# A change to a kernel

A Trainium2 kernel in raw Bass. Each change is traced through the code before it is run; then its result is given, and at the end why.

## The inputs

The reference program's inputs, by name, type and shape:

~~~text
x: float32 [16, 128, 128]
fside_BxSxS_0: float32 [16, 128, 128]
itok_B_0_5: int32 [16]
itok_B_0_2: int32 [16]
itok_B_0_7: int32 [16]
L0_cond_braak_embed: float32 [6, 128]
L0_attn_Wq: float32 [128, 128]
L0_attn_Wk: float32 [128, 128]
L0_attn_Wv: float32 [128, 128]
L0_attn_Wo: float32 [128, 128]
L0_cond2_Wi0: float32 [5, 128, 512]
L0_cond2_Wi1: float32 [5, 128, 512]
L0_cond2_Wo: float32 [5, 512, 128]
L0_cond2_sWi0: float32 [128, 512]
L0_cond2_sWi1: float32 [128, 512]
L0_cond2_sWo: float32 [512, 128]
L0_cond2_g0: float32 [256, 128]
L0_cond2_g1: float32 [128, 2]
L0_ffn_Wg: float32 [128, 8]
L0_ffn_bg: float32 [8]
L0_ffn_We: float32 [8, 128, 128]
L0_ffn_be: float32 [8, 128]
L1_cond_W1: float32 [128, 32]
L1_cond_b1: float32 [32]
L1_cond_v: float32 [32]
L1_attn_Wq: float32 [128, 128]
L1_attn_Wk: float32 [128, 128]
L1_attn_Wv: float32 [128, 256]
L1_attn_Wg: float32 [128, 256]
L1_attn_Wo: float32 [256, 128]
L1_attn_gn_weight: float32 [64]
L1_cond2_weight: float32 [8, 128, 128]
L1_cond2_bias: float32 [8, 128]
L1_ffn_w1: float32 [512, 128]
L1_ffn_b1: float32 [512]
L1_ffn_w2: float32 [128, 512]
L1_ffn_b2: float32 [128]
~~~

## The kernel

This version passes the check below. Parts that the changes do not touch are left out, as marked.

~~~python
from contextlib import ExitStack
import concourse.bass as bass
from concourse import mybir
F32 = mybir.dt.float32
BF16 = mybir.dt.bfloat16
F16 = mybir.dt.float16
FP8 = mybir.dt.float8e4
I32 = mybir.dt.int32
ALU = mybir.AluOpType
ACT = mybir.ActivationFunctionType
AX = mybir.AxisListType.X
P = 128
B = 16
NEG = -1.0e30
H0, DH0 = 16, 8
HQ = 4
QUARTERS = H0 // HQ
E0, FF = 5, 512
FC = FF // P
NE = 8
A1 = 32
H1, DV1 = 4, 64
VD = H1 * DV1
PAIR = 2
PAIRS = B // PAIR
def ge(eng, sem, count):
    if isinstance(count, int) and count <= 0:
        return
    eng.wait_ge(sem, count)
def apart(eng, passed):
    eng.sem_inc(passed, 1)
def row(t):
    return slice(t, t + 1) if isinstance(t, int) else bass.ds(t, 1)
def steps(eng, lag, step, ahead=0, count=B):
    head = (max(lag, 2) + 3) // 2 * 2
    last = (count - ahead) // 2 * 2
    for t in range(head):
        step(t, t % 2, t // 2)
    with eng.Fori(head // 2, last // 2) as k:
        step(2 * k, 0, k)
        step(2 * k + 1, 1, k)
    for t in range(last, count + lag):
        step(t, t % 2, t // 2)
def live(t, lag, count=B):
    return not isinstance(t, int) or 0 <= t - lag < count
def layer0_attention(nc, D, on, mask_loads):
    sb, sem, bank, xx, ident, idx, load = on.sb, on.sem, on.bank, on.xx, on.ident, on.idx, on.load
    emb = sb("emb", [P, 6, P])
    kt = sb("kt", [P, B, P])
    vs = sb("vs", [P, 2, P])
    wqk = sb("wqk", [P, 4, P])
    wv = sb("wv", [P, P])
    wo = sb("wo", [P, P])
    rope0 = sb("rope0", [P, 4, P])
    own = sb("own", [P, HQ])
    identb = sb("identb", [P, P], BF16)
    causalf = sb("causalf", [P, P])
    causal = sb("causal", [P, HQ, P], BF16)
    qts = sb("qts", [P, 2, P])
    nmc = sb("nmc", [P, 2])
    pc = sb("pc", [P, 2, P])
    sumc = sb("sumc", [P, 2])
    rc = sb("rc", [P, 2])
    pn = sb("pn", [P, 2, P])
    pts = sb("pts", [P, 2, P])
    yts = sb("yts", [P, 2, P])
    rtmp = sb("rtmp", [P, 4, P])
    qkr = sb("qkr", [P, 2, 2, P])
    kbd = sb("kbd", [P, 2, HQ, P])
    vz = sb("vz", [P, 2, H0, 32])
    nmh = sb("nmh", [P, 2, HQ])
    ph = sb("ph", [P, 2, HQ, P])
    pth = sb("pth", [P, 2, HQ, P])
    sumh = sb("sumh", [P, 2, H0])
    rh = sb("rh", [P, H0, DH0])
    rhs_ = sb("rhs", [P, H0])
    rbt = sb("rbt", [P, P])
    aot = sb("aot", [P, P])
    s_idx, s_ident, s_x, s_emb, s_wqk, s_wvo, s_rope0, s_small0 = (sem(n) for n in (
        "s_idx", "s_ident", "s_x", "s_emb", "s_wqk", "s_wvo", "s_rope0", "s_small0"))
    s_in = [sem("s_in_first"), sem("s_in_rest")]
    s_vs = [sem("s_vs0"), sem("s_vs1")]
    (a_bf, a_zero, a_qt, a_s, a_max, a_exp, a_rec, a_pn, a_ptp, a_pt, a_ytp, a_yt, a_qk, a_vp, a_v, a_rt, a_rope, a_kbd,
     a_hs, a_hm, a_he, a_ht, a_hev_d, a_hev_a, a_pv, a_rs, a_rh, a_rbp, a_rb, a_aot, a_ow, a_x) = (sem(n) for n in (
         "a_bf", "a_zero", "a_qt", "a_s", "a_max", "a_exp", "a_rec", "a_pn", "a_ptp", "a_pt", "a_ytp", "a_yt", "a_qk",
         "a_vp", "a_v", "a_rt", "a_rope", "a_kbd", "a_hs", "a_hm", "a_he", "a_ht", "a_hev_d", "a_hev_a", "a_pv", "a_rs",
         "a_rh", "a_rbp", "a_rb", "a_aot", "a_ow", "a_x"))
    FIRST = 4
    with nc.Block() as block:
        @block.sync
        def _(sp):
            sp.dma_start(idx[:, :, :], D["idx"]).then_inc(s_idx, 16)
            sp.dma_start(emb[:, :, :], D["emb"]).then_inc(s_emb, 16)
            sp.dma_start(xx[:, 1, 0:FIRST], D["xt"][:, 0:FIRST]).then_inc(s_in[0], 16)
            sp.dma_start(kt[:, 0:FIRST], D["kt"][:, 0:FIRST]).then_inc(s_in[0], 16)
            def step(t, p, k):
                ge(sp, a_ytp, t - 1)
                sp.dma_start(vs[:, p, :], D["v"][row(t)].rearrange("o t d -> (o t) d")).then_inc(s_vs[p], 16)
                if isinstance(t, int) and t == 1:
                    sp.dma_start(xx[:, 1, FIRST:B], D["xt"][:, FIRST:B]).then_inc(s_in[1], 16)
                    sp.dma_start(kt[:, FIRST:B], D["kt"][:, FIRST:B]).then_inc(s_in[1], 16)
                    sp.dma_start(xx[:, 0], D["x"]).then_inc(s_x, 16)
                if isinstance(t, int) and t == 3:
                    load.start(sp, "gated")
            steps(sp, 0, step)
            for group in ("mixture", "pooling", "retention", "quantized"):
                load.start(sp, group)
            sp.wait_ge(s_idx, 16)
            mask_loads(sp)
        @block.gpsimd
        def _(pool):
            pool.memset(vz[:, :, :, :], 0.0).then_inc(a_zero, 1)
            pool.wait_ge(s_idx, 16)
            pool.wait_ge(s_emb, 16)
            pool.wait_ge(s_small0, 32)
            pool.wait_ge(s_in[0], 32)
            def step(t, p, k):
                if isinstance(t, int) and t == 3:
                    pool.wait_ge(s_in[1], 32)
                if live(t, -1):
                    c, q = t + 1, 1 - p
                    stage = pool.value_load(idx[0:1, 0, row(c)], min_val=0, max_val=5)
                    ge(pool, a_s, c - 1)
                    apart(pool, on.passed_pool)
                    pool.tensor_tensor(qts[:, q, :], xx[:, 1, row(c), :].rearrange("p o s -> p (o s)"),
                                       emb[:, bass.ds(stage, 1), :].rearrange("p o s -> p (o s)"),
                                       ALU.add).then_inc(a_qt, 1)
                if live(t, 0):
                    ge(pool, a_rope, t + 1)
                    ge(pool, a_hs, 4 * (t - 1))
                    apart(pool, on.passed_pool)
                    for j in range(HQ):
                        ins = pool.tensor_scalar(kbd[:, p, j, :], qkr[:, p, 1, :], own[:, j:j + 1], 1.0, ALU.mult, ALU.mult)
                    ins.then_inc(a_kbd, 1)
            step(-1, 1, -1)
            steps(pool, 0, step, ahead=1)
        @block.tensor
        def _(pe):
            pe.wait_ge(s_in[0], 32)
            pe.wait_ge(s_ident, 16)
            pe.wait_ge(s_wqk, 16)
            pe.wait_ge(s_wvo, 32)
            pe.wait_ge(a_bf, 2)
            def scores(h, q, g):
                n = 4 * h + g
                b = bank[3 + g % 2]
                ge(pe, a_he, n - 1)
                if g == 0:
                    ge(pe, a_kbd, h + 1)
                pe.matmul(b, qkr[32 * g:32 * g + 32, q, 0, :], kbd[32 * g:32 * g + 32, q, :, :],
                          start=True, stop=False)
                pe.matmul(b, identb[:, :], causal[:, :, :], start=False, stop=True).then_inc(a_hs, 1)
            def turn(h, g):
                n = 4 * h + g
                b = bank[5 + g % 2]
                ge(pe, a_he, n + 1)
                ge(pe, a_hev_d if g % 2 == 0 else a_hev_a, 2 * h + g // 2)
                for j in range(HQ):
                    ins = pe.transpose(b[:, j * P:(j + 1) * P], ph[:, g % 2, j, :], ident[:, :])
                ins.then_inc(a_ht, 1)
            def weigh(h, q, g):
                ge(pe, a_hev_d if g % 2 == 0 else a_hev_a, 2 * h + g // 2 + 1)
                if g == 0:
                    ge(pe, a_v, h + 1)
                    ge(pe, a_aot, h)
                for j in range(HQ):
                    ins = pe.matmul(bank[7][32 * g:32 * g + 32, 0:P], vz[:, q, HQ * g + j, :], pth[:, g % 2, j, :],
                                    start=(j == 0), stop=(j == HQ - 1), tile_position=(0, 32 * g))
                ins.then_inc(a_pv, 1)
            def step(t, p, k):
                c, h, o = t, t - 1, t - 2
                q = 1 - p
                if isinstance(t, int) and t == 3:
                    pe.wait_ge(s_in[1], 32)
                if live(t, 1):
                    scores(h, q, 0)
                if live(t, 2):
                    turn(o, 3)
                    ge(pe, a_rh, o + 1)
                    ge(pe, a_x, o)
                    pe.transpose(bank[1][:, 0:P], rh[:, :, :].rearrange("p h d -> p (h d)"), ident[:, :]).then_inc(a_rbp, 1)
                    weigh(o, p, 2)
                if live(t, 0):
                    ge(pe, a_pt, c + 1)
                    ge(pe, s_vs[p], 16 * (k + 1))
                    pe.matmul(bank[0][:, 0:P], vs[:, p, :], pts[:, p, :], start=True, stop=True).then_inc(a_ytp, 1)
                if live(t, 1):
                    scores(h, q, 1)
# ... lines 189 to 191 left out
                if live(t, 0):
                    ge(pe, a_yt, c + 1)
                    ge(pe, a_rt, c)
                    for j in range(4):
                        ins = pe.matmul(bank[2][:, j * P:(j + 1) * P], wqk[:, j, :], yts[:, p, :], start=True, stop=True)
                    ins.then_inc(a_qk, 1)
                    pe.matmul(bank[0][:, 0:P], yts[:, p, :], wv[:, :], start=True, stop=True).then_inc(a_vp, 1)
                if live(t, 1):
                    scores(h, q, 2)
                    turn(h, 1)
                    weigh(h, q, 0)
                if live(t, -1):
                    ge(pe, a_qt, c + 2)
                    ge(pe, a_v, c + 1)
                    pe.matmul(bank[0][:, 0:P], qts[:, q, :], kt[:, row(c + 1), :], start=True, stop=True).then_inc(a_s, 1)
                if live(t, 1):
                    scores(h, q, 3)
                if live(t, 2):
                    ge(pe, a_aot, o + 1)
                    pe.matmul(bank[1][:, 0:P], aot[:, :], wo[:, :], start=True, stop=True)
                    pe.matmul(bank[1][:, P:2 * P], wo[:, :], aot[:, :], start=True, stop=True).then_inc(a_ow, 1)
                if live(t, 1):
                    turn(h, 2)
                    weigh(h, q, 1)
                if live(t, -1):
                    ge(pe, a_pn, c + 2)
                    pe.transpose(bank[0][:, 0:P], pn[:, q, :], ident[:, :]).then_inc(a_ptp, 1)
            step(-1, 1, -1)
            steps(pe, 2, step, ahead=1)
        @block.scalar
        def _(act):
            act.dma_start(ident[:, :], D["ident"]).then_inc(s_ident, 16)
            act.dma_start(wqk[:, :, :], D["wqk"]).then_inc(s_wqk, 16)
            act.dma_start(wv[:, :], D["wv"]).then_inc(s_wvo, 16)
            act.dma_start(wo[:, :], D["wo"]).then_inc(s_wvo, 16)
            act.dma_start(causalf[:, :], D["causal"]).then_inc(s_small0, 16)
            act.dma_start(own[:, :], D["own"]).then_inc(s_small0, 16)
            act.dma_start(rope0[:, :, :], D["rope0"]).then_inc(s_rope0, 16)
            act.wait_ge(a_zero, 1)
            def exps(h, q, g):
                ge(act, a_hm, 4 * h + g + 1)
                ge(act, a_ht, 4 * h + g - 1)
                if g == 0:
                    ge(act, a_rs, h - 1)
                for j in range(HQ):
                    ins = act.activation(ph[:, g % 2, j, :], bank[3 + g % 2][:, j * P:(j + 1) * P], ACT.Exp,
                                         bias=nmh[:, g % 2, j:j + 1], accum_out=sumh[:, q, HQ * g + j:HQ * g + j + 1])
                ins.then_inc(a_he, 1)
            def turned(h, g):
                ge(act, a_ht, 4 * h + g + 1)
                ge(act, a_pv, 4 * h + g - 1)
                act.activation(pth[:, g % 2, :, :], bank[5 + g % 2], ACT.Copy).then_inc(a_hev_a, 1)
            act.preload_act_table(ACT.Exp)
            def step(t, p, k):
                c, h, o = t, t - 1, t - 2
                q = 1 - p
                if live(t, 2):
                    turned(o, 3)
                if live(t, 1):
                    exps(h, q, 0)
                if live(t, 0):
                    ge(act, a_ytp, c + 1)
                    ge(act, a_vp, c - 1)
                    act.activation(yts[:, p, :], bank[0][:, 0:P], ACT.Copy).then_inc(a_yt, 1)
                if live(t, 2):
                    ge(act, a_rbp, o + 1)
                    ge(act, a_aot, o)
                    act.activation(rbt[:, :], bank[1][:, 0:P], ACT.Copy).then_inc(a_rb, 1)
                if live(t, 1):
                    exps(h, q, 1)
                if live(t, 0):
                    ge(act, a_vp, c + 1)
                    ge(act, a_pv, 4 * (c - 1))
                    for j in range(HQ):
                        ins = act.activation(vz[:, p, j:H0:HQ, DH0 * j:DH0 * (j + 1)],
                                             bank[0][:, 0:P].rearrange("p (g j d) -> p g j d", g=4, j=HQ)[:, :, j, :],
                                             ACT.Copy)
                    ins.then_inc(a_v, 1)
                if live(t, 1):
                    turned(h, 1)
                    exps(h, q, 2)
                if live(t, -1):
                    ge(act, a_max, c + 2)
                    ge(act, a_pn, c)
                    act.activation(pc[:, q, :], bank[0][:, 0:P], ACT.Exp, bias=nmc[:, q:q + 1],
                                   accum_out=sumc[:, q:q + 1]).then_inc(a_exp, 1)
                if live(t, 1):
                    exps(h, q, 3)
                if live(t, -1):
                    ge(act, a_ptp, c + 2)
                    ge(act, a_ytp, c)
                    act.activation(pts[:, q, :], bank[0][:, 0:P], ACT.Copy).then_inc(a_pt, 1)
            step(-1, 1, -1)
            steps(act, 2, step, ahead=1)
        @block.vector
        def _(dve):
            dve.wait_ge(s_ident, 16)
            dve.tensor_copy(identb[:, :], ident[:, :]).then_inc(a_bf, 1)
            dve.wait_ge(s_small0, 32)
            dve.tensor_copy(causal[:, :, :], causalf[:, :].unsqueeze(1).to_broadcast([P, HQ, P])).then_inc(a_bf, 1)
            dve.wait_ge(s_rope0, 16)
            def maxima(h, g):
                ge(dve, a_hs, 4 * h + g + 1)
                ge(dve, a_he, 4 * h + g - 1)
                dve.tensor_reduce(nmh[:, g % 2, :], bank[3 + g % 2].rearrange("p (h k) -> p h k", h=HQ), AX, ALU.max,
                                  negate=True).then_inc(a_hm, 1)
            def turned(h, g):
                ge(dve, a_ht, 4 * h + g + 1)
                ge(dve, a_pv, 4 * h + g - 1)
                dve.tensor_copy(pth[:, g % 2, :, :], bank[5 + g % 2]).then_inc(a_hev_d, 1)
            def step(t, p, k):
                c, h, o = t, t - 1, t - 2
                q = 1 - p
                if live(t, 2):
                    ge(dve, a_he, 4 * (o + 1))
                    dve.reciprocal(rhs_[:, :], sumh[:, p, :]).then_inc(a_rs, 1)
                    ge(dve, a_rs, o + 1)
                    ge(dve, a_rbp, o)
                    dve.tensor_copy(rh[:, :, :], rhs_[:, :].unsqueeze(2).to_broadcast([P, H0, DH0])).then_inc(a_rh, 1)
                if live(t, 1):
                    maxima(h, 0)
                    maxima(h, 1)
                    turned(h, 0)
                if live(t, 2):
                    ge(dve, a_pv, 4 * (o + 1))
                    ge(dve, a_rb, o + 1)
                    ge(dve, a_ow, o)
                    dve.tensor_tensor(aot[:, :], bank[7][:, 0:P], rbt[:, :], ALU.mult).then_inc(a_aot, 1)
                if live(t, 0):
                    ge(dve, a_qk, c + 1)
                    ge(dve, a_rope, c)
                    dve.tensor_tensor(rtmp[:, :, :], bank[2].rearrange("p (j s) -> p j s", j=4), rope0[:, :, :],
                                      ALU.mult).then_inc(a_rt, 1)
                    ge(dve, a_rt, c + 1)
                    ge(dve, a_hs, 4 * (c - 1))
                    ge(dve, a_kbd, c - 1)
                    dve.tensor_tensor(qkr[:, p, :, :], rtmp[:, 0:4:2, :], rtmp[:, 1:4:2, :], ALU.add).then_inc(a_rope, 1)
                if live(t, 1):
                    maxima(h, 2)
                if live(t, -1):
                    ge(dve, a_s, c + 2)
                    ge(dve, a_exp, c)
                    dve.tensor_reduce(nmc[:, q:q + 1], bank[0][:, 0:P], AX, ALU.max, negate=True).then_inc(a_max, 1)
                if live(t, 1):
                    maxima(h, 3)
                if live(t, -1):
                    ge(dve, a_exp, c + 2)
                    dve.reciprocal(rc[:, q:q + 1], sumc[:, q:q + 1]).then_inc(a_rec, 1)
                    ge(dve, a_rec, c + 2)
                    ge(dve, a_ptp, c)
                    dve.tensor_scalar(pn[:, q, :], pc[:, q, :], rc[:, q:q + 1], None, ALU.mult).then_inc(a_pn, 1)
                if live(t, 1):
                    turned(h, 2)
# ... lines 345 to 353 left out
def layer0_gated_ffn(nc, D, on):
    sb, sem, bank, xx, idx, load = on.sb, on.sem, on.bank, on.xx, on.idx, on.load
# ... lines 356 to 387 left out
    with nc.Block() as block:
        @block.sync
        def _(sp):
            def step(t, p, k):
                ge(sp, b_dn[0], t - 1)
                e = sp.value_load(idx[0:1, 1, row(t)], min_val=0, max_val=E0 - 1)
                sp.dma_start(ewi[:, p, 0, :], D["ewi0"][bass.ds(e, 1)].rearrange("o d f -> (o d) f")).then_inc(s_ew[p], 16)
                sp.dma_start(ewi[:, p, 1, :], D["ewi1"][bass.ds(e, 1)].rearrange("o d f -> (o d) f")).then_inc(s_ew[p], 16)
                sp.dma_start(ewo[:, p, :, :], D["ewo"][bass.ds(e, 1)].rearrange("o p c d -> (o p) c d")).then_inc(s_ew[p], 16)
            steps(sp, 0, step)
        @block.tensor
        def _(pe):
            load.wait(pe, "gated")
            def up(t, w, wi):
                ge(pe, b_hid[w], t)
                for j in range(2):
                    for c in range(FC):
                        ins = pe.matmul(bank[2 * w + j][:, c * P:(c + 1) * P], wi[:, j, c * P:(c + 1) * P],
                                        xx[:, 1, row(t), :], start=True, stop=True)
                ins.then_inc(b_up[w], 1)
            def down(t, p, w, w_out):
                ge(pe, b_hid[w], t + 1)
                for c in range(FC):
                    ins = pe.matmul(bank[4 + p][:, w * P:(w + 1) * P], w_out[:, c, :], hid[:, p, w, c * P:(c + 1) * P],
                                    start=(c == 0), stop=(c == FC - 1))
                ins.then_inc(b_dn[w], 1)
            def step(t, p, k):
                if live(t, 0):
                    up(t, 1, load["swi"])
                if live(t, 1):
                    ge(pe, b_est, t - 2)
                    down(t - 1, 1 - p, 0, ewo[:, 1 - p])
                if live(t, 0):
                    ge(pe, s_ew[p], 48 * (k + 1))
                    up(t, 0, ewi[:, p])
                if live(t, 1):
                    down(t - 1, 1 - p, 1, load["swo"])
            steps(pe, 1, step)
            pe.wait_ge(b_est, B)
            pe.matmul(bank[6][:, 0:B], load["g0"][:, 0, :], est[:, 0, :, 0], start=True, stop=False)
            pe.matmul(bank[6][:, 0:B], load["g0"][:, 1, :], est[:, 1, :, 0], start=False, stop=True).then_inc(b_g, 1)
            pe.wait_ge(b_relu, 1)
            pe.matmul(bank[7][:, 0:B], load["g1"][:, 0, :], hgate[:, :], start=True, stop=True)
            pe.matmul(bank[7][:, B:2 * B], load["g1"][:, 1, :], hgate[:, :], start=True, stop=True).then_inc(b_l, 1)
            load.wait(pe, "mixture")
            for b in range(B):
                pe.wait_ge(b_c, b + 1)
                ins = pe.matmul(bank[6][:, b * NE:(b + 1) * NE], on.c2t[:, b, :], load["wgate"][:, :], start=True, stop=True)
            ins.then_inc(on.b_logits, 1)
        @block.scalar
        def _(act):
            act.preload_act_table(ACT.Gelu_apprx_tanh)
            def step(t, p, k):
                for w, lag in ((1, 0), (0, 0)):
                    if live(t, lag):
                        ge(act, b_up[w], t + 1)
                        ge(act, b_hid[w], t)
                        act.activation(gel[:, w, :], bank[2 * w], ACT.Gelu_apprx_tanh).then_inc(b_gel[w], 1)
                    if w == 1 and live(t, 2):
                        o = t - 2
                        ge(act, b_dn[0], o + 1)
                        ge(act, b_dn[1], o + 1)
                        act.activation(est[:, :, row(o), :], bank[4 + p][:, 0:2 * P].rearrange("p (w s) -> p w s", w=2),
                                       ACT.Copy).then_inc(b_est, 1)
            steps(act, 2, step)
            act.preload_act_table(ACT.Exp)
            act.wait_ge(b_d, 1)
            act.activation(eg[:, :, :], dg[:, :, :], ACT.Exp).then_inc(b_e, 1)
            act.wait_ge(b_w, 1)
            for b in range(B):
                act.activation(est1[:, b, :], est[:, 1, b, :], ACT.Copy, scale=wg[:, 1, b:b + 1]).then_inc(b_sh, 1)
        @block.vector
        def _(dve):
            def bias_parts(t):
                if t == 0:
                    load.wait(dve, "mixture")
                    dve.memset(on.ones3[:, :], 1.0).then_inc(on.b_bias, 1)
                    dve.tensor_copy(be1[:, :], be[:, :]).then_inc(b_be1, 1)
                if t == 1:
                    dve.wait_ge(b_be1, 1)
                    dve.tensor_tensor(res1[:, :], be[:, :], be1[:, :], ALU.subtract).then_inc(b_res1, 1)
                    dve.wait_ge(b_res1, 1)
                    dve.tensor_copy(be2[:, :], res1[:, :]).then_inc(b_be2, 1)
                if t == 2:
                    dve.wait_ge(b_be2, 1)
                    dve.tensor_tensor(res2[:, :], res1[:, :], be2[:, :], ALU.subtract).then_inc(b_res2, 1)
                    dve.tensor_scalar(bsel[:, :], be1[:, :], sel3[:, 0:1], None, ALU.mult).then_inc(b_bsel, 1)
                if t == 3:
                    dve.wait_ge(b_res2, 1)
                    dve.tensor_copy(be3[:, :], res2[:, :]).then_inc(b_be3, 1)
                    dve.wait_ge(b_bsel, 1)
                    dve.scalar_tensor_tensor(bsel2[:, :], be2[:, :], sel3[:, 1:2], bsel[:, :], ALU.mult,
                                             ALU.add).then_inc(b_bsel2, 1)
                    dve.wait_ge(b_be3, 1)
                    dve.wait_ge(b_bsel2, 1)
                    dve.scalar_tensor_tensor(beb[:, :], be3[:, :], sel3[:, 2:3], bsel2[:, :], ALU.mult,
                                             ALU.add).then_inc(on.b_bias, 1)
            def step(t, p, k):
                if isinstance(t, int) and t < 4:
                    bias_parts(t)
                for w in (1, 0):
                    ge(dve, b_gel[w], t + 1)
                    ge(dve, b_dn[w], t - 1)
                    dve.tensor_tensor(hid[:, p, w, :], gel[:, w, :], bank[2 * w + 1], ALU.mult).then_inc(b_hid[w], 1)
            steps(dve, 0, step)
            dve.wait_ge(b_g, 1)
            dve.tensor_scalar(hgate[:, :], bank[6][:, 0:B], 0.0, None, ALU.max).then_inc(b_relu, 1)
            dve.wait_ge(b_l, 1)
            dve.tensor_copy(lg[:, :, :], bank[7][:, 0:2 * B].rearrange("p (w b) -> p w b", w=2)).then_inc(b_lc, 1)
            dve.wait_ge(b_lc, 1)
            dve.tensor_tensor(mg[:, :], lg[:, 0, :], lg[:, 1, :], ALU.max).then_inc(b_m, 1)
            dve.wait_ge(b_m, 1)
            dve.tensor_tensor(dg[:, :, :], lg[:, :, :], mg[:, :].unsqueeze(1).to_broadcast([P, 2, B]),
                              ALU.subtract).then_inc(b_d, 1)
            dve.wait_ge(b_e, 1)
            dve.tensor_tensor(sg[:, :], eg[:, 0, :], eg[:, 1, :], ALU.add).then_inc(b_s, 1)
            dve.wait_ge(b_s, 1)
            dve.reciprocal(rg[:, :], sg[:, :]).then_inc(b_r, 1)
            dve.wait_ge(b_r, 1)
            dve.tensor_tensor(wg[:, :, :], eg[:, :, :], rg[:, :].unsqueeze(1).to_broadcast([P, 2, B]),
                              ALU.mult).then_inc(b_w, 1)
            dve.wait_ge(b_w, 1)
            for b in range(B):
                dve.wait_ge(b_sh, b + 1)
                dve.scalar_tensor_tensor(on.c2t[:, b, :], est[:, 0, b, :], wg[:, 0, b:b + 1], est1[:, b, :],
                                         ALU.mult, ALU.add).then_inc(b_c, 1)
def layer0_mixture(nc, D, on):
    sb, sem, bank, xx, ident, load = on.sb, on.sem, on.bank, on.xx, on.ident, on.load
    L = sb("L", [P, B, NE])
    L2 = sb("L2", [P, B, NE])
# ... lines 518 to 542 left out
    with nc.Block() as block:
        @block.gpsimd
        def _(pool):
            def step(t, p, k):
                if live(t, 2):
                    ge(pool, c_xs, t - 1)
                    pool.tensor_copy(xx[:, 0, row(t - 2), :].rearrange("p o s -> p (o s)"), xs[:, p, :]).then_inc(c_xx, 1)
            steps(pool, 2, step)
        @block.tensor
        def _(pe):
            pe.wait_ge(on.b_bias, 2)
            def step(t, p, k):
                if live(t, 0):
                    ge(pe, c_c2, t + 1)
                    ge(pe, c_lo, t - 1)
                    ge(pe, c_hi, t - 1)
                    for j in range(2):
                        b = bank[2 * p + j]
                        pe.matmul(b, on.ones3[:, :], on.beb[:, j * 512:(j + 1) * 512], start=True, stop=False)
                        ins = pe.matmul(b, c2s[:, p, :], load["we"][:, j * 512:(j + 1) * 512], start=False, stop=True)
                    ins.then_inc(c_y, 1)
                if live(t, 2):
                    o = t - 2
                    ge(pe, c_xs, o + 1)
                    ge(pe, c_xt, o - 1)
                    pe.transpose(bank[4 + p][:, 0:P], xs[:, p, :], ident[:, :]).then_inc(c_xp, 1)
            steps(pe, 2, step)
        @block.scalar
        def _(act):
            for b in range(2):
                act.activation(c2s[:, b, :], on.c2t[:, b, :], ACT.Copy).then_inc(c_c2, 1)
            act.wait_ge(c_r, 1)
            act.activation(e2[:, :], dd[:, :], ACT.Exp).then_inc(c_e, 1)
            act.wait_ge(c_g, 1)
            def step(t, p, k):
                if live(t, 0):
                    ge(act, c_y, t + 1)
                    ge(act, c_ys, t - 1)
                    for e in range(4):
                        ins = act.activation(yw[:, p, e, :], bank[2 * p][:, e * P:(e + 1) * P], ACT.Copy,
                                             scale=gs[:, row(t), e:e + 1].rearrange("p o e -> p (o e)"))
                    ins.then_inc(c_lo, 1)
                if live(t, -2):
                    apart(act, on.passed_act)
                    act.activation(c2s[:, p, :], on.c2t[:, row(t + 2), :].rearrange("p o s -> p (o s)"), ACT.Copy).then_inc(c_c2, 1)
                if live(t, 2):
                    o = t - 2
                    ge(act, c_xp, o + 1)
                    act.activation(xx[:, 1, row(o), :], bank[4 + p][:, 0:P], ACT.Copy).then_inc(c_xt, 1)
            steps(act, 2, step, ahead=2)
        @block.vector
        def _(dve):
# ... lines 595 to 597 left out
            lb = bank[6][:, 0:B * NE].rearrange("p (b e) -> p b e", e=NE)
            rank = load["rank"][:, :].unsqueeze(1).to_broadcast([P, B, NE])
            def wide(a):
                return a[:, :].unsqueeze(2).to_broadcast([P, B, NE])
            dve.wait_ge(on.b_logits, 1)
            own(dve.tensor_tensor(L[:, :, :], lb, load["bg"][:, :].unsqueeze(1).to_broadcast([P, B, NE]), ALU.add), c_t)
            dve.wait_ge(c_t, 1)
            own(dve.tensor_reduce(m1[:, :], L[:, :, :], AX, ALU.max), c_t)
            dve.wait_ge(c_t, 2)
            own(dve.tensor_tensor(eq1[:, :, :], L[:, :, :], wide(m1), ALU.is_equal), c_t)
            dve.wait_ge(c_t, 3)
            own(dve.tensor_tensor(rk1[:, :, :], eq1[:, :, :], rank, ALU.mult), c_t)
            dve.wait_ge(c_t, 4)
            own(dve.tensor_reduce(k1[:, :], rk1[:, :, :], AX, ALU.max), c_t)
            dve.wait_ge(c_t, 5)
            own(dve.tensor_tensor(o1[:, :, :], rk1[:, :, :], wide(k1), ALU.is_equal), c_t)
            dve.wait_ge(c_t, 6)
            own(dve.scalar_tensor_tensor(L2[:, :, :], o1[:, :, :], NEG, L[:, :, :], ALU.mult, ALU.add), c_t)
            dve.wait_ge(c_t, 7)
            own(dve.tensor_reduce(m2[:, :], L2[:, :, :], AX, ALU.max), c_t)
            dve.wait_ge(c_t, 8)
            dve.tensor_tensor(dd[:, :], m2[:, :], m1[:, :], ALU.subtract).then_inc(c_r, 1)
            own(dve.tensor_tensor(eq2[:, :, :], L2[:, :, :], wide(m2), ALU.is_equal), c_t)
            dve.wait_ge(c_t, 9)
# ... lines 622 to 638 left out
            def step(t, p, k):
# ... lines 640 to 645 left out
                if live(t, 1):
# ... lines 647 to 649 left out
                    ge(dve, c_xs, o - 1)
                    dve.tensor_reduce(ys[:, q, :], yw[:, q, :, :].rearrange("p e o -> p o e"), AX, ALU.add).then_inc(c_ys, 1)
                    ge(dve, c_ys, o + 1)
                    ge(dve, c_xp, o - 1)
# ... lines 654 to 657 left out
def layer1_attention(nc, D, on):
    sb, sem, bank, xx, ident, load, mk = on.sb, on.sem, on.bank, on.xx, on.ident, on.load, on.mk
# ... lines 660 to 691 left out
    with nc.Block() as block:
        @block.gpsimd
        def _(pool):
            pool.memset(qbd[:, :, :, :], 0.0).then_inc(e_zero, 1)
            pool.memset(half[:, :], -0.5).then_inc(e_half, 1)
            pool.wait_ge(e_half, 1)
            def step(t, p, k):
                if live(t, 0):
                    ge(pool, d_zp, t - 1)
                    pool.tensor_copy(xd[:, p, :], xx[:, 0, row(t), :].rearrange("p o s -> p (o s)")).then_inc(d_xd, 1)
                if live(t, 3):
                    q = 1 - p
                    ge(pool, e_ss, t - 2)
                    ge(pool, e_cg, t - 4)
                    apart(pool, on.passed_pool)
                    pool.tensor_scalar(sv[:, :], ss[:, q, :], 1e-5, 1.0, ALU.add, ALU.mult).then_inc(e_sv, 1)
                    ge(pool, e_sv, t - 2)
                    pool.tensor_tensor(rs[:, q, :], sv[:, :], half[:, :], ALU.pow).then_inc(e_rs, 1)
            steps(pool, 3, step)
        @block.tensor
        def _(pe):
            load.wait(pe, "pooling")
            load.wait(pe, "retention")
            pe.wait_ge(e_wo, 2)
            def step(t, p, k):
                q = 1 - p
                if live(t, 0):
                    ge(pe, d_pt, t - 1)
                    pe.matmul(bank[6][0:A1, 0:P], load["w1a"][:, :], xx[:, 1, row(t), :], start=True, stop=True).then_inc(d_u, 1)
                if live(t, 3):
                    ge(pe, e_sd, t - 2)
                    ge(pe, e_v, t - 2)
                    ge(pe, e_cg, t - 3)
                    for h in range(H1):
                        ins = pe.matmul(bank[3][:, h * DV1:(h + 1) * DV1], sd[:, q, h, :], v1[:, q, h * DV1:(h + 1) * DV1],
                                        start=True, stop=True)
                    ins.then_inc(e_o, 1)
                if live(t, 2):
                    ge(pe, d_z, t - 1)
                    ge(pe, e_rt, t - 2)
                    for j in range(4):
                        ins = pe.matmul(bank[0][:, j * P:(j + 1) * P], load["wqk1"][:, j, :], zs[:, p, :], start=True, stop=True)
                    ins.then_inc(e_qk, 1)
                if live(t, 0):
                    ge(pe, d_th, t + 1)
                    ge(pe, d_z, t - 1)
                    pe.matmul(bank[7][:, 0:P], load["vb"][:, :], th[:, p, :], start=True, stop=True).then_inc(d_sc, 1)
                if live(t, 2):
                    ge(pe, e_zg, t - 2)
                    pe.matmul(bank[1], zs[:, p, :], load["wvg"][:, :], start=True, stop=True).then_inc(e_vg, 1)
                if live(t, 1):
                    ge(pe, d_pn, t)
                    ge(pe, d_th, t + 1 if live(t, 0) else B)
                    pe.transpose(bank[6][:, 0:P], pnd[:, q, :], ident[:, :]).then_inc(d_tp, 1)
                if live(t, 4):
                    ge(pe, e_ct, t - 3)
                    ge(pe, e_x, t - 4)
                    for c in range(2):
                        pe.matmul(bank[5][:, 0:P], cgt[:, p, c * P:(c + 1) * P], wo1g[:, c, :], start=(c == 0), stop=(c == 1))
                if live(t, 2):
                    ge(pe, e_qbd, t - 1)
                    ge(pe, e_sd, t - 2)
                    pe.matmul(bank[2], qk1[:, p, 1, :], qbd[:, p, :, :], start=True, stop=True).then_inc(e_st, 1)
                if live(t, 4):
                    for c in range(2):
                        ins = pe.matmul(bank[5][:, P:2 * P], wo1g[:, c, :], cgt[:, p, c * P:(c + 1) * P], start=(c == 0), stop=(c == 1))
                    ins.then_inc(e_ow, 1)
                if live(t, 3):
                    ge(pe, e_cg, t - 2)
                    ge(pe, e_ct, t - 3)
                    for c in range(2):
                        ins = pe.transpose(bank[4][:, c * P:(c + 1) * P], cg[:, q, c * P:(c + 1) * P], ident[:, :])
                    ins.then_inc(e_tp, 1)
                if live(t, 1):
                    ge(pe, d_pt, t)
                    ge(pe, d_xd, t)
                    ge(pe, d_sm, t + 1 if live(t, 0) else B)
                    pe.matmul(bank[7][:, 0:P], xd[:, q, :], pdt[:, q, :], start=True, stop=True).then_inc(d_zp, 1)
            steps(pe, 4, step)
        @block.scalar
        def _(act):
            load.wait(act, "pooling")
            act.preload_act_table(ACT.Exp)
            act.wait_ge(e_zero, 1)
            def step(t, p, k):
                q = 1 - p
                if live(t, 2):
                    ge(act, d_zp, t - 1)
                    ge(act, e_vg, t - 3)
                    act.activation(zs[:, p, :], bank[7][:, 0:P], ACT.Copy).then_inc(d_z, 1)
                if live(t, 0):
                    ge(act, d_u, t + 1)
                    ge(act, d_sc, t - 1)
                    act.activation(th[:, p, :], bank[6][0:A1, 0:P], ACT.Tanh, bias=load["b1a"][:, 0:1]).then_inc(d_th, 1)
                if live(t, 3):
                    ge(act, e_o, t - 2)
                    ge(act, e_ss, t - 4)
                    act.activation(sq[:, q, :], bank[3][:, 0:VD], ACT.Square, scale=DV1 ** -0.5).then_inc(e_sq, 1)
                if live(t, 2):
                    ge(act, e_rope, t - 1)
                    ge(act, e_st, t - 3)
                    for h in range(H1):
                        r = slice(32 * h, 32 * h + 32)
                        ins = act.activation(qbd[r, p, h, :], qk1[r, p, 0, :], ACT.Copy)
                    ins.then_inc(e_qbd, 1)
                    ge(act, e_vg, t - 1)
                    ge(act, e_o, t - 3)
                    act.activation(v1[:, p, :], bank[1][:, 0:VD], ACT.Copy).then_inc(e_v, 1)
                    ge(act, e_zg, t - 3)
                    act.activation(tg[:, p, :], bank[1][:, VD:2 * VD], ACT.Tanh, scale=0.5).then_inc(e_tg, 1)
                if live(t, 0):
                    ge(act, d_nm, t + 1)
                    ge(act, d_pn, t - 1)
                    act.activation(pd[:, p, :], sm[:, p, :], ACT.Exp, bias=nmd[:, p:p + 1],
                                   accum_out=sumd[:, p:p + 1]).then_inc(d_e, 1)
                if live(t, 1):
                    ge(act, d_tp, t)
                    ge(act, d_zp, t - 2)
                    act.activation(pdt[:, q, :], bank[6][:, 0:P], ACT.Copy).then_inc(d_pt, 1)
                if live(t, 3):
                    ge(act, e_tp, t - 2)
                    ge(act, e_ow, t - 4)
                    act.activation(cgt[:, q, :], bank[4][:, 0:VD], ACT.Copy).then_inc(e_ct, 1)
            steps(act, 3, step)
        @block.vector
        def _(dve):
# ... lines 818 to 821 left out
            def step(t, p, k):
                q = 1 - p
                if live(t, 3):
                    ge(dve, e_sq, t - 2)
                    ge(dve, e_rs, t - 4)
                    dve.tensor_reduce(ss[:, q, :], sq[:, q, :].rearrange("p (h d) -> p h d", h=H1), AX, ALU.add).then_inc(e_ss, 1)
                if live(t, 2):
                    ge(dve, e_qk, t - 1)
# ... lines 830 to 836 left out
                if live(t, 0):
# ... lines 838 to 841 left out
                    ge(dve, d_sm, t + 1)
                    dve.tensor_reduce(nmd[:, p:p + 1], sm[:, p, :], AX, ALU.max, negate=True).then_inc(d_nm, 1)
                if live(t, 3):
                    ge(dve, e_rs, t - 2)
# ... lines 846 to 860 left out
                if live(t, 0):
# ... lines 862 to 867 left out
                    ge(dve, d_tp, t - 1)
                    dve.tensor_scalar(pnd[:, p, :], pd[:, p, :], rd[:, p:p + 1], None, ALU.mult).then_inc(d_pn, 1)
                if live(t, 4):
                    ge(dve, e_ow, t - 3)
# ... lines 872 to 875 left out
def layer1_quantized_ffn(nc, D, on, out):
    sb, sem, bank, xx, idx, load = on.sb, on.sem, on.bank, on.xx, on.idx, on.load
    W = PAIR * P
# ... lines 879 to 890 left out
    with nc.Block() as block:
        @block.sync
        def _(sp):
            def step(g, p, k):
                if live(g, 2, PAIRS):
                    ge(sp, f_fin, g - 1)
                    sp.dma_start(out[pair(g - 2)].rearrange("b s d -> s b d"), fin[:, p, :, :]).then_inc(s_out[p], 16)
            steps(sp, 2, step, count=PAIRS)
            sp.wait_ge(s_out[0], 16 * (PAIRS // 2))
            sp.wait_ge(s_out[1], 16 * (PAIRS // 2))
        @block.gpsimd
        def _(pool):
            load.wait(pool, "quantized")
            def step(g, p, k):
                ge(pool, f_ys, g - 1)
                apart(pool, on.passed_pool)
                for b in range(PAIR):
                    e = pool.value_load(idx[0:1, 2, row(PAIR * g + b)], min_val=0, max_val=7)
                    ins = pool.tensor_copy(wsel[:, p, b, :], load["wsub"][:, bass.ds(e, 1), :].rearrange("p o d -> p (o d)"))
                ins.then_inc(f_w, 1)
            steps(pool, 0, step, count=PAIRS)
        @block.tensor
        def _(pe):
            load.wait(pe, "quantized")
            pe.wait_ge(f_q, 2)
            def step(g, p, k):
                q = 1 - p
                if live(g, 0, PAIRS):
                    ge(pe, f_w, g + 1)
                    ge(pe, f_ys, g - 1)
                    for b in range(PAIR):
                        ins = pe.matmul(bank[p][:, b * P:(b + 1) * P], wsel[:, p, b, 0:P], xx[:, 1, row(PAIR * g + b), :],
                                        start=True, stop=True)
                    ins.then_inc(f_y, 1)
                if live(g, 1, PAIRS):
                    ge(pe, f_ys, g)
                    ge(pe, f_hq, g - 2)
                    for c in range(FC):
                        ins = pe.matmul(bank[2 + 2 * q + c // 2][:, c % 2 * W:(c % 2 + 1) * W], load["w1f"][:, c, :],
                                        ysb[:, q, :], start=True, stop=True)
                    ins.then_inc(f_h, 1)
                if live(g, 2, PAIRS):
                    ge(pe, f_hq, g - 1)
                    ge(pe, f_o16, g - 3)
                    apart(pe, on.passed_pe)
                    for b in range(PAIR):
                        for c in range(FC):
                            ins = pe.matmul(bank[6 + p][:, b * P:(b + 1) * P], hq[:, p, c, b * P:(b + 1) * P], wq8[:, c, :],
                                            start=(c == 0), stop=(c == FC - 1))
                    ins.then_inc(f_o, 1)
            steps(pe, 2, step, count=PAIRS)
        @block.scalar
        def _(act):
            load.wait(act, "quantized")
            def step(g, p, k):
                ge(act, f_h, g + 1)
                ge(act, f_o, g - 1)
                apart(act, on.passed_act)
                for c in range(FC):
                    ins = act.activation(hq[:, p, c, :], bank[2 + 2 * p + c // 2][:, c % 2 * W:(c % 2 + 1) * W], ACT.Relu,
                                         bias=load["b1f"][:, c:c + 1], saturate=False)
                ins.then_inc(f_hq, 1)
            steps(act, 0, step, count=PAIRS)
        @block.vector
        def _(dve):
            load.wait(dve, "quantized")
            dve.tensor_copy(wq8[:, :, :], load["w2f"][:, :, :], saturate=False).then_inc(f_q, 1)
            dve.tensor_copy(bq[:, :], load["b2f"][:, :]).then_inc(f_q, 1)
            dve.wait_ge(f_q, 2)
            def step(g, p, k):
                if live(g, 0, PAIRS):
                    ge(dve, f_y, g + 1)
                    ge(dve, f_h, g - 1)
                    for b in range(PAIR):
                        ins = dve.tensor_scalar(ysb[:, p, b * P:(b + 1) * P], bank[p][:, b * P:(b + 1) * P],
                                                wsel[:, p, b, P:P + 1], None, ALU.add)
                    ins.then_inc(f_ys, 1)
                if live(g, 2, PAIRS):
                    ge(dve, f_o, g - 1)
                    ge(dve, f_fin, g - 3)
                    dve.tensor_tensor(o16[:, p, :, :], bank[6 + p][:, 0:W].rearrange("p (b d) -> p b d", b=PAIR),
                                      bq[:, :].unsqueeze(1).to_broadcast([P, PAIR, P]), ALU.add).then_inc(f_o16, 1)
                    ge(dve, f_o16, g - 1)
                    ge(dve, s_out[p], 16 * (k - 1))
                    dve.tensor_tensor(fin[:, p, :, :], o16[:, p, :, :], xx[:, 0, pair(g - 2), :], ALU.add).then_inc(f_fin, 1)
            steps(dve, 2, step, count=PAIRS)
class Loads:
    def __init__(self, sb, sem, D):
        self.sb, self.sem, self.D, self.groups, self.sems, self.tensors = sb, sem, D, {}, {}, {}
    def add(self, group, name, shape, dt=F32):
# ... lines 981 to 993 left out
def build(nc, D, out, last_phase=5):
    with ExitStack() as ctx:
        on = Chip()
        on.sb = lambda name, shape, dt=F32: ctx.enter_context(nc.sbuf_tensor(name, shape, dt))
        on.sem = lambda name: ctx.enter_context(nc.semaphore(name))
        ps = ctx.enter_context(nc.psum_tensor("ps", [P, 8, 512], F32))
        on.bank = [ps[:, i, :] for i in range(8)]
        on.xx = on.sb("xx", [P, 2, B, P])
        on.ident = on.sb("ident", [P, P])
        on.idx = on.sb("idx", [1, 3, B], I32)
        on.mk = on.sb("mk", [P, B, P + 1])
# ... lines 1005 to 1039 left out
        def phase(part, *more):
            with ExitStack() as scratch:
                on.sb = lambda name, shape, dt=F32: scratch.enter_context(nc.sbuf_tensor(name, shape, dt))
                part(nc, D, on, *more)
        phase(layer0_attention, mask_loads)
        if last_phase >= 1:
            phase(layer0_gated_ffn)
        if last_phase >= 2:
            phase(layer0_mixture)
        if last_phase >= 3:
            phase(layer1_attention)
        if last_phase >= 5:
            phase(layer1_quantized_ffn, out)
        else:
            src = {0: on.xx[:, 0], 1: on.c2t, 2: on.xx[:, 0], 3: on.xx[:, 0], 4: on.xx[:, 0]}[last_phase]
            s_dbg = on.sem("s_dbg")
            with nc.Block() as block:
                @block.sync
                def _(sp):
                    for g in load.groups:
                        load.wait(sp, g)
                    sp.wait_ge(on.s_mk, 16 * B)
                    sp.dma_start(out.rearrange("b s d -> s b d"), src[:, :, :]).then_inc(s_dbg, 16)
                    sp.wait_ge(s_dbg, 16)
def constants():
    import numpy as np
    f = np.float32
    s = np.arange(P, dtype=f)
    inv = (1.0 / f(10000.0) ** (np.arange(0, DH0, 2, dtype=f) / f(DH0))).astype(f)
    ang = np.outer(inv, s).astype(f)
    pair = (np.arange(P) % DH0) // 2
    cos, sin = np.cos(ang).astype(f)[pair], np.sin(ang).astype(f)[pair]
    sin = np.where((np.arange(P) % 2 == 0)[:, None], -sin, sin)
    scale = f(DH0 ** -0.5)
    rope0 = np.stack([cos * scale, sin * scale, cos, sin], 1).astype(f)
    own = ((np.arange(P)[:, None] // DH0) % HQ == np.arange(HQ)[None]).astype(f)
    causal = np.where(np.arange(P)[None] > np.arange(P)[:, None], NEG, 0.0)
    causal = causal.astype(f)
    rank = np.broadcast_to((NE - np.arange(NE)).astype(f), (P, NE))
    j, l = np.arange(P)[:, None], np.arange(P)[None]
    keeps = [l <= j, l >= j, l != j, l != j, l != j]
    masks = np.stack([np.concatenate([np.where(m, 0.0, NEG), m.sum(1, keepdims=True)], 1) for m in keeps]).astype(f)
    dk = P // H1
    inv1 = (1.0 / f(10000.0) ** (np.arange(0, dk, 2, dtype=f) / f(dk))).astype(f)
    ang1 = np.outer(inv1, s).astype(f)
    at = (np.arange(P) % dk) % (dk // 2)
    cos1, sin1 = np.cos(ang1).astype(f)[at], np.sin(ang1).astype(f)[at]
    sin1 = np.where((np.arange(P) % dk < dk // 2)[:, None], -sin1, sin1)
    scale1 = f(dk ** -0.5)
    rope1 = np.stack([cos1 * scale1, sin1 * scale1, cos1, sin1], 1).astype(f)
    gamma = 1.0 - 2.0 ** (-5.0 - np.arange(H1))
    rel = np.arange(P)[None] - np.arange(P)[:, None]
    decay = np.where(rel[:, None] >= 0, gamma[None, :, None] ** np.maximum(rel, 0)[:, None], 0.0).astype(f)
    late = {"rank": rank, "sel3": np.eye(3, dtype=f), "masks": masks,
            "rope1": rope1, "decay": decay}
    return {**late, "ident": np.eye(P, dtype=f), "rope0": rope0,
            "own": own, "causal": causal}
def layouts(i):
    import numpy as np
    swap = np.arange(P) ^ 1
    wq, wk = np.transpose(i["L0_attn_Wq"]), np.transpose(i["L0_attn_Wk"])
    swap1 = np.arange(P) ^ (P // H1 // 2)
    q1, k1 = i["L1_attn_Wq"], i["L1_attn_Wk"]
    def chunks(w):
        return np.transpose(w.reshape(-1, P, w.shape[-1]), (1, 0, 2))
    def rows(v, n=P):
        return np.broadcast_to(v, (n,) + v.shape)
    late = {
        "swi": np.stack([i["L0_cond2_sWi0"], i["L0_cond2_sWi1"]], 1), "swo": chunks(i["L0_cond2_sWo"]),
        "ewi0": i["L0_cond2_Wi0"], "ewi1": i["L0_cond2_Wi1"],
        "ewo": np.transpose(i["L0_cond2_Wo"].reshape(E0, FC, P, P), (0, 2, 1, 3)),
        "g0": chunks(i["L0_cond2_g0"]), "g1": np.repeat(i["L0_cond2_g1"][:, :, None], P, 2),
        "wgate": i["L0_ffn_Wg"], "we": np.transpose(i["L0_ffn_We"], (2, 0, 1)).reshape(P, NE * P),
        "bg": rows(i["L0_ffn_bg"]), "be": rows(i["L0_ffn_be"].reshape(-1), 3),
        "w1a": i["L1_cond_W1"], "vb": np.repeat(i["L1_cond_v"][:, None], P, 1), "b1a": i["L1_cond_b1"][:, None],
        "wqk1": np.stack([q1, q1[:, swap1], k1, k1[:, swap1]], 1),
        "wvg": np.concatenate([i["L1_attn_Wv"], i["L1_attn_Wg"]], 1), "wo1": chunks(i["L1_attn_Wo"]),
        "gn": np.concatenate([i["L1_attn_gn_weight"]] * 2)[:, None],
        "wsub": np.concatenate([np.transpose(i["L1_cond2_weight"], (2, 0, 1)), np.transpose(i["L1_cond2_bias"])[:, :, None]], 2),
        "w1f": np.transpose(i["L1_ffn_w1"]).reshape(P, FC, P), "b1f": np.transpose(i["L1_ffn_b1"].reshape(FC, P)),
        "w2f": chunks(np.transpose(i["L1_ffn_w2"])), "b2f": rows(i["L1_ffn_b2"]),
    }
    return {
        **late, "idx": np.stack([i["itok_B_0_5"], i["itok_B_0_2"], i["itok_B_0_7"]])[None],
        "x": np.transpose(i["x"], (1, 0, 2)), "xt": np.transpose(i["x"], (2, 0, 1)),
        "kt": np.transpose(i["fside_BxSxS_0"], (2, 0, 1)), "v": i["fside_BxSxS_0"],
# ... lines 1126 to 1129 left out
def kernel(**inputs):
    import numpy as np
    import concourse.bacc as bacc
    from concourse.bass_utils import run_bass_kernel_spmd
    nc = bacc.Bacc("TRN2", target_bir_lowering=False, num_devices=1)
    arrays, D = {}, {}
    for name, a in {**layouts({k: np.asarray(v) for k, v in inputs.items()}), **constants()}.items():
        a = np.ascontiguousarray(a)
        arrays[f"in_{name}"] = a
        D[name] = nc.dram_tensor(f"in_{name}", a.shape, mybir.dt.from_np(a.dtype), kind="ExternalInput").ap()
    out = nc.dram_tensor("out_0_dram", (B, P, P), F32, kind="ExternalOutput").ap()
# ... lines 1141 to 1143 left out
~~~

## The check

Each version is built for the chip and then run in the instruction-level simulator with its race detector on. The run must end, and the outputs must be finite and agree with the reference within bounds. A version can fail by a data race, a semaphore race, a deadlock, NaN or inf, wrong values, a read of memory that it has not written, or a refusal by the build. The simulator fills memory that was never written with NaN and refuses most reads of bytes that still belong to an earlier tile.

## Change 1, to the kernel above

~~~diff
--- before.py
+++ after.py
@@ -53,9 +53,7 @@
     wo = sb("wo", [P, P])
     rope0 = sb("rope0", [P, 4, P])
     own = sb("own", [P, HQ])
-    identb = sb("identb", [P, P], BF16)
-    causalf = sb("causalf", [P, P])
-    causal = sb("causal", [P, HQ, P], BF16)
+    causal = sb("causal", [P, P])
     qts = sb("qts", [P, 2, P])
     nmc = sb("nmc", [P, 2])
     pc = sb("pc", [P, 2, P])
@@ -68,6 +66,7 @@
     qkr = sb("qkr", [P, 2, 2, P])
     kbd = sb("kbd", [P, 2, HQ, P])
     vz = sb("vz", [P, 2, H0, 32])
+    nsh = sb("nsh", [P, 2, HQ, P])
     nmh = sb("nmh", [P, 2, HQ])
     ph = sb("ph", [P, 2, HQ, P])
     pth = sb("pth", [P, 2, HQ, P])
@@ -80,9 +79,9 @@
         "s_idx", "s_ident", "s_x", "s_emb", "s_wqk", "s_wvo", "s_rope0", "s_small0"))
     s_in = [sem("s_in_first"), sem("s_in_rest")]
     s_vs = [sem("s_vs0"), sem("s_vs1")]
-    (a_bf, a_zero, a_qt, a_s, a_max, a_exp, a_rec, a_pn, a_ptp, a_pt, a_ytp, a_yt, a_qk, a_vp, a_v, a_rt, a_rope, a_kbd,
+    (a_zero, a_qt, a_s, a_max, a_exp, a_rec, a_pn, a_ptp, a_pt, a_ytp, a_yt, a_qk, a_vp, a_v, a_rt, a_rope, a_kbd,
      a_hs, a_hm, a_he, a_ht, a_hev_d, a_hev_a, a_pv, a_rs, a_rh, a_rbp, a_rb, a_aot, a_ow, a_x) = (sem(n) for n in (
-         "a_bf", "a_zero", "a_qt", "a_s", "a_max", "a_exp", "a_rec", "a_pn", "a_ptp", "a_pt", "a_ytp", "a_yt", "a_qk",
+         "a_zero", "a_qt", "a_s", "a_max", "a_exp", "a_rec", "a_pn", "a_ptp", "a_pt", "a_ytp", "a_yt", "a_qk",
          "a_vp", "a_v", "a_rt", "a_rope", "a_kbd", "a_hs", "a_hm", "a_he", "a_ht", "a_hev_d", "a_hev_a", "a_pv", "a_rs",
          "a_rh", "a_rbp", "a_rb", "a_aot", "a_ow", "a_x"))
     FIRST = 4
@@ -140,16 +139,14 @@
             pe.wait_ge(s_ident, 16)
             pe.wait_ge(s_wqk, 16)
             pe.wait_ge(s_wvo, 32)
-            pe.wait_ge(a_bf, 2)
             def scores(h, q, g):
                 n = 4 * h + g
                 b = bank[3 + g % 2]
-                ge(pe, a_he, n - 1)
+                ge(pe, a_hm, n - 1)
                 if g == 0:
                     ge(pe, a_kbd, h + 1)
                 pe.matmul(b, qkr[32 * g:32 * g + 32, q, 0, :], kbd[32 * g:32 * g + 32, q, :, :],
-                          start=True, stop=False)
-                pe.matmul(b, identb[:, :], causal[:, :, :], start=False, stop=True).then_inc(a_hs, 1)
+                          start=True, stop=True).then_inc(a_hs, 1)
             def turn(h, g):
                 n = 4 * h + g
                 b = bank[5 + g % 2]
@@ -224,7 +221,7 @@
             act.dma_start(wqk[:, :, :], D["wqk"]).then_inc(s_wqk, 16)
             act.dma_start(wv[:, :], D["wv"]).then_inc(s_wvo, 16)
             act.dma_start(wo[:, :], D["wo"]).then_inc(s_wvo, 16)
-            act.dma_start(causalf[:, :], D["causal"]).then_inc(s_small0, 16)
+            act.dma_start(causal[:, :], D["causal"]).then_inc(s_small0, 16)
             act.dma_start(own[:, :], D["own"]).then_inc(s_small0, 16)
             act.dma_start(rope0[:, :, :], D["rope0"]).then_inc(s_rope0, 16)
             act.wait_ge(a_zero, 1)
@@ -234,7 +231,7 @@
                 if g == 0:
                     ge(act, a_rs, h - 1)
                 for j in range(HQ):
-                    ins = act.activation(ph[:, g % 2, j, :], bank[3 + g % 2][:, j * P:(j + 1) * P], ACT.Exp,
+                    ins = act.activation(ph[:, g % 2, j, :], nsh[:, g % 2, j, :], ACT.Exp, scale=-1.0,
                                          bias=nmh[:, g % 2, j:j + 1], accum_out=sumh[:, q, HQ * g + j:HQ * g + j + 1])
                 ins.then_inc(a_he, 1)
             def turned(h, g):
@@ -285,16 +282,15 @@
             steps(act, 2, step, ahead=1)
         @block.vector
         def _(dve):
-            dve.wait_ge(s_ident, 16)
-            dve.tensor_copy(identb[:, :], ident[:, :]).then_inc(a_bf, 1)
             dve.wait_ge(s_small0, 32)
-            dve.tensor_copy(causal[:, :, :], causalf[:, :].unsqueeze(1).to_broadcast([P, HQ, P])).then_inc(a_bf, 1)
             dve.wait_ge(s_rope0, 16)
             def maxima(h, g):
                 ge(dve, a_hs, 4 * h + g + 1)
                 ge(dve, a_he, 4 * h + g - 1)
-                dve.tensor_reduce(nmh[:, g % 2, :], bank[3 + g % 2].rearrange("p (h k) -> p h k", h=HQ), AX, ALU.max,
-                                  negate=True).then_inc(a_hm, 1)
+                for j in range(HQ):
+                    ins = dve.tensor_tensor_reduce(nsh[:, g % 2, j, :], causal[:, :], bank[3 + g % 2][:, j * P:(j + 1) * P],
+                                                   1.0, -3 * NEG, ALU.subtract, ALU.min, nmh[:, g % 2, j:j + 1])
+                ins.then_inc(a_hm, 1)
             def turned(h, g):
                 ge(dve, a_ht, 4 * h + g + 1)
                 ge(dve, a_pv, 4 * h + g - 1)
@@ -1073,7 +1069,7 @@
     scale = f(DH0 ** -0.5)
     rope0 = np.stack([cos * scale, sin * scale, cos, sin], 1).astype(f)
     own = ((np.arange(P)[:, None] // DH0) % HQ == np.arange(HQ)[None]).astype(f)
-    causal = np.where(np.arange(P)[None] > np.arange(P)[:, None], NEG, 0.0)
+    causal = np.where(np.arange(P)[None] > np.arange(P)[:, None], -NEG, 0.0)
     causal = causal.astype(f)
     rank = np.broadcast_to((NE - np.arange(NE)).astype(f), (P, NE))
     j, l = np.arange(P)[:, None], np.arange(P)[None]
~~~

### Trace

1. The hunks in order.
- SBUF: `identb`, `causalf` and the BF16 `causal` [P, HQ, P] go. `causal` becomes [P, P] F32.
- SBUF: `nsh` [P, 2, HQ, P] F32 is added.
- Semaphores: `a_bf` leaves both the name tuple and the string tuple.
- PE: `pe.wait_ge(a_bf, 2)` goes. `scores` waits on `a_hm` instead of `a_he`. The identity matmul goes, and the score matmul has start and stop both True and carries `a_hs`.
- ACT: the mask DMA lands in `causal`. `exps` reads `nsh` with `scale=-1.0`.
- DVE: the two casts and the `s_ident` wait go. `maxima` becomes four `tensor_tensor_reduce` instructions that write `nsh` and `nmh`, the last of them incrementing `a_hm`.
- Host: the causal constant becomes `-NEG` above the diagonal.

2. Names. Both tuples lose exactly `a_bf`, so the remaining 31 targets and 31 strings keep their pairing. In the printed code `identb` had one reader (the removed matmul) and `causalf` one reader (the removed cast). Lines 189 to 191 are left out. By their place in `step` they belong to the tensor engine, and the diff does not touch them.

3. Arithmetic. Is the sign chain right? For an allowed key, nsh = 0 - s = -s. For a masked key, nsh = 1e30 - s. The min over keys is min(-s) = -max(s), which is what the old `negate=True` gave. The exponent is -1.0 * nsh + nmh = s - max(s), at most 0. For a masked key it is about -1e30, and the exponential is 0. Every query row has the diagonal key, so the min is never the mask value. The initial value -3 * NEG = 3e30 lies above every element and below the F32 maximum, so it does not win the min. The factor 1.0 changes nothing. The operand order matters: in0 is `causal` and in1 is the bank, so subtract gives causal - score. The sign closes.

4. Mask orientation. The scores have `qkr[..., q, 0, :]` stationary, so queries are on partitions, and `kbd` moving, so keys are free within each head. The host mask has index [partition, free] with free > partition masked. Each head slice `bank[...][:, j * P:(j + 1) * P]` meets the same [P, P] mask. This agrees with the old broadcast.

5. Operand legality. `tensor_tensor_reduce` reads one SBUF tensor and one PSUM tensor. The Trainium skill's PSUM page allows VectorE at most one tensor input from PSUM, and that limit is kept. Outputs are F32 in SBUF, and `nmh[:, g % 2, j:j + 1]` is [P, 1] and 4-byte aligned. All shapes are [128, 128]. The positional arguments read as output, two inputs, scale, initial scalar, two operations, accumulator. The Trainium skill does not say how the builder orders them; two floats, two ALU operations and a final [P, 1] view fit that reading.

6. First writer of each read.
- `causal`: written by the ACT-queue DMA on `s_small0`. DVE holds at `dve.wait_ge(s_small0, 32)`, and the only two DMAs on that semaphore are `causal` and `own`. At 32 both have landed, so the shared count is unambiguous.
- `nsh`: all four j slices are written before the increment of `a_hm`, which `exps` awaits at 4h+g+1.
- `ident`: PE still waits for `s_ident`, and no printed DVE line in this phase reads it any more.

7. Bank reuse. The PE wait moves from exp completion to maxima completion. Does ACT still read banks 3 or 4? The only such read was in `exps`, and it now takes `nsh`. First trips: n=0 waits for -1, skipped; n=1 waits for 0, skipped, and uses bank 4. n=2 on bank 3 waits `a_hm` >= 1, meaning maxima n=0 has finished. Middle: h=7, g=1 gives n=29, bank 4, waits for 28, meaning n=27 finished, the previous user of bank 4. Last: n=63 waits for 62, meaning n=61. The DVE read precedes each rewrite. `a_hm` rises on the fourth instruction only, behind the other three of its group on the strict-FIFO VectorE.

8. `nsh` reuse. `maxima` n overwrites the slot that exps n-2 read. `ge(dve, a_he, 4 * h + g - 1)` waits for n-1 completed exp groups, so number n-2 is done. For n=2 that is `a_he` >= 1. For h=15, g=3 it is 62, covering exp n=61. `nmh` has the same protection. Within a group, the four instructions write disjoint `nsh` slices and disjoint `nmh` columns and read none of each other's outputs, so no same-engine read-after-write arises.

9. Did the old `a_he` wait in `scores` protect something else by transitivity? `turn` has its own `ge(pe, a_he, n + 1)` before reading `ph`, and its own wait for banks 5 and 6. `exps` waits `a_ht` 4h+g-1 before rewriting `ph`. `weigh` waits for `pth`, `a_v` and `a_aot`. Bank 0 follows `a_pt`, `a_yt`, `a_v` and `a_pn`, and bank 2 follows `a_rt`. `sumh` is rewritten after `a_rs` >= h-1, the reciprocal of h-2. Every user listed here has a wait other than the removed one.

10. `a_hs` count. It rises once per `scores`, as before, now on the first and only matmul. Pool waits 4(t-1) before reusing `kbd[:, p]`, and DVE the same for `qkr[:, p]`; for t=2 that is 4, all groups of h=0. Those matmuls read both operands, so moving the increment onto them keeps the meaning.

11. TensorE row tiles. Scores g=0 and g=2 occupy different row tiles and both write bank 3. The PSUM page warns that writes from different row tiles into one bank at once collide. The `a_hm` wait puts the DVE read of the earlier result between them. Adjacent groups use banks 3 and 4. With start=True over the full bank and all four quadrants, the result overwrites and no stale bits join. This closes.

12. Removed `a_bf`. PE loses an implied `s_small0` wait. It reads neither `own` nor `causal`; Pool builds `kbd` after its own `pool.wait_ge(s_small0, 32)`. Nothing hangs on the lost wait.

13. Deadlock. exps n needs maxima n, maxima n needs scores n and exps n-2, and scores n needs maxima n-2. All edges go to earlier work, and the new wait is met earlier than the old one. `turned` and `turn` keep their order. No cycle appears.

14. Space. Freed: 256 + 512 + 1024 = 1792 B per partition. Added: 512 + 4096 = 4608 B. Growth is 2816 B. The persistent total is partly in left-out lines, and the growth is small.

15. Forecast. No race, cycle or wrong sign was found. The riskiest new access is the overwrite of `nsh` two groups later, closed by `ge(dve, a_he, 4 * h + g - 1)`; the earlier rewrite of banks 3 and 4 is closed by `ge(pe, a_hm, n - 1)`. What remains open is the builder's acceptance of the new instruction's argument form. The version is expected to pass.

Verdict before the run: it passes the check (chance of passing: 86 in 100).

### Result

The version was refused by the build.

~~~text
AssertionError: tensor_tensor_reduce: (op0=subtract, op1=min) has no custom-DVE op; supported combos are [('add', 'add'), ('add', 'max'), ('add', 'min'), ('mult', 'add'), ('mult', 'max'), ('subtract', 'max')]
  line 349, in _: steps(dve, 2, step, ahead=1)
  line 38, in steps: step(t, t % 2, t // 2)
  line 308, in step: maxima(h, 0)
  line 291, in maxima: ins = dve.tensor_tensor_reduce(nsh[:, g % 2, j, :], causal[:, :], bank[3 + g % 2][:, j * P:(j + 1) * P],
~~~

## Trying a fix

The build refuses `tensor_tensor_reduce` because no custom-DVE op exists for `op0=subtract`, `op1=min`. Line 291 is the call in `maxima`, reached from `maxima(h, 0)` at line 308; the change set it off by writing `ALU.subtract, ALU.min`. The message lists min only with add. The consumer needs the bias -max(s), and `exps` with `scale=-1.0` needs the negated masked score, so the patch keeps the min form and lets the bank hold -s. Then add gives `causal` + (-s), the value intended. The sign can enter through `rope0`: its entries 0 and 1 carry `scale` and build only the query half of `qkr`; entries 2 and 3 build the key half. Subtract with max would give a positive maximum and need a further negation. No other printed line calls this instruction.

~~~diff
--- before.py
+++ after.py
@@ -290,5 +290,5 @@
                 for j in range(HQ):
                     ins = dve.tensor_tensor_reduce(nsh[:, g % 2, j, :], causal[:, :], bank[3 + g % 2][:, j * P:(j + 1) * P],
-                                                   1.0, -3 * NEG, ALU.subtract, ALU.min, nmh[:, g % 2, j:j + 1])
+                                                   1.0, -3 * NEG, ALU.add, ALU.min, nmh[:, g % 2, j:j + 1])
                 ins.then_inc(a_hm, 1)
             def turned(h, g):
@@ -1067,5 +1067,5 @@
     cos, sin = np.cos(ang).astype(f)[pair], np.sin(ang).astype(f)[pair]
     sin = np.where((np.arange(P) % 2 == 0)[:, None], -sin, sin)
-    scale = f(DH0 ** -0.5)
+    scale = -f(DH0 ** -0.5)
     rope0 = np.stack([cos * scale, sin * scale, cos, sin], 1).astype(f)
     own = ((np.arange(P)[:, None] // DH0) % HQ == np.arange(HQ)[None]).astype(f)
~~~

The pair add and min is on the printed list. An allowed key gives 0 + (-s), a masked key 1e30 - s, and the min is -max(s), so `exps` still yields exp(s - max(s)). Negating the query factors is exact in F32. No wait, count or tile changes. The remaining risk is a second refusal or a value fault in the custom op that the first refusal hid, or a left-out reader of `rope0`, which is unlikely. Chance of passing: 85 in 100.

The patched version passed the check.

The run confirms that the build accepts add with min and that the outputs agree with the reference; it was not a run on a chip. The patch cures the fault and gives up no part of the change and no overlap. Neither hunk was tested alone. The sign could instead enter through the key planes of `rope0`, entries 2 and 3. The forecast's remark on a left-out reader of `rope0` was a guess at left-out lines.

## Why change 1 failed

The deciding rule is that `tensor_tensor_reduce`, a fused two-operation reduce, builds only for the operation pairs that the builder has an op for; support for each operation alone does not make the pair. The rule comes from the message alone. Before the change `maxima` used `dve.tensor_reduce` with the single operation `ALU.max`, and the mask was added by the tensor engine, so no pair was asked for.

On a chip. The build refuses this version, so no program exists and nothing reaches a chip.

The trace in hindsight. Step 5 went wrong. It tested the memories, dtypes, shapes and argument order of `dve.tensor_tensor_reduce`, but took any "two ALU operations" as acceptable. The pair `ALU.subtract, ALU.min` was never asked about as a pair. Step 15 narrowed the open point to the builder's "argument form", which the message does not fault.

The printed code gives a ground for doubt but not the list. In the printed code, the change introduces the only call of `tensor_tensor_reduce`, so no printed passing line shows this pair accepted. The Trainium skill's VectorE page says that each instruction is an index into a table of micro-op programs, so a fused combination is not free by default. Knowledge of the builder's table would have settled the case before the run.

The sign chain of step 3 holds as arithmetic, and the patched version reaches the same values through the negated query scale. The semaphore counts of steps 7, 8 and 10 hold on recount, as do the 31 names of step 2 and the 2816 B of step 14. None of them bears on the refusal.

To carry over. When a change brings in a fused two-operation reduce such as `tensor_tensor_reduce`, check its exact (op0, op1) pair against the builder's supported list, besides memories, dtypes and shapes. If the pair must change, carry the sign through to the operand that feeds it, as the negated query scale does here.
